# A change to a kernel

A Trainium2 kernel in raw Bass. Each change is traced through the code before it is run; then its result is given, and at the end why.

## The inputs

From the reference program:

~~~python
kernel_name = 'mk_conv_seq_d1_conv_nchw512_r2_6f6ea7'
_drawn_inputs = setup_inputs
def setup_inputs(seed: int=0):
    np.random.seed(seed)
    _w = jnp.asarray
    def _rec_inputs():
        import jax
        import jax.numpy as jnp
        _gk = jax.random.key(seed)
        x = 7.22e-05 + 1 * jax.random.normal(jax.random.fold_in(_gk, 1), (4, 256, 32, 32), jnp.float32)
        return x
    x = _rec_inputs()
    def _L0_conv_setup():
        import jax, jax.numpy as jnp
        import numpy as np
        N_HEADS = 4
        N_GROUPS = 32
        EPS = 1e-05
        def _group_norm(x, w, b):
            bsz, c, h, wd = x.shape
            xg = x.reshape(bsz, N_GROUPS, c // N_GROUPS, h, wd)
            mean = xg.mean(axis=(2, 3, 4), keepdims=True)
            var = xg.var(axis=(2, 3, 4), keepdims=True)
            xg = (xg - mean) * jax.lax.rsqrt(var + EPS)
            x = xg.reshape(bsz, c, h, wd)
            return x * w[None, :, None, None] + b[None, :, None, None]
        def _conv1x1(x, w, b):
            return jnp.einsum('bchw,oc->bohw', x, w) + b[None, :, None, None]
        key = jax.random.key(seed)
        ks = jax.random.split(key, 6)
        c = 256
        x = jax.random.normal(ks[0], (4, c, 32, 32), dtype=jnp.float32)
        s = 1.0 / np.sqrt(c)
        wq = jax.random.normal(ks[1], (c, c), dtype=jnp.float32) * s
        wk = jax.random.normal(ks[2], (c, c), dtype=jnp.float32) * s
        wv = jax.random.normal(ks[3], (c, c), dtype=jnp.float32) * s
        wp = jax.random.normal(ks[4], (c, c), dtype=jnp.float32) * s
        zeros = jnp.zeros((c,), dtype=jnp.float32)
        return {'x': x, 'gn_w': jnp.ones((c,), dtype=jnp.float32), 'gn_b': zeros, 'wq': wq, 'bq': zeros, 'wk': wk, 'bk': zeros, 'wv': wv, 'bv': zeros, 'wp': wp, 'bp': zeros}
    _L0_conv_all = _L0_conv_setup()
    _L0_conv_in = {k: v for k, v in _L0_conv_all.items() if k in ('gn_w', 'gn_b', 'wq', 'bq', 'wk', 'bk', 'wv', 'bv', 'wp', 'bp')}
    del _L0_conv_all
    return {'x': x, 'L0_conv_gn_w': _L0_conv_in['gn_w'], 'L0_conv_gn_b': _L0_conv_in['gn_b'], 'L0_conv_wq': _L0_conv_in['wq'], 'L0_conv_bq': _L0_conv_in['bq'], 'L0_conv_wk': _L0_conv_in['wk'], 'L0_conv_bk': _L0_conv_in['bk'], 'L0_conv_wv': _L0_conv_in['wv'], 'L0_conv_bv': _L0_conv_in['bv'], 'L0_conv_wp': _L0_conv_in['wp'], 'L0_conv_bp': _L0_conv_in['bp']}
def setup_inputs(seed=0):
    import zlib
    import numpy as np
    out = dict(_drawn_inputs(seed))
    spreads = {'L0_conv_gn_w': (1.0, 0.2),
     'L0_conv_gn_b': (0.0, 0.1),
     'L0_conv_bq': (0.0, 0.8),
     'L0_conv_bk': (0.0, 0.8),
     'L0_conv_bv': (0.0, 0.1),
     'L0_conv_bp': (0.0, 0.1)}
    factors = {}
    for name, (base, spread) in spreads.items():
        noise = np.random.default_rng([zlib.crc32(name.encode()), seed]).standard_normal(out[name].shape)
        drawn = base * np.exp(spread * noise) if base else spread * noise
        out[name] = jnp.asarray(drawn.astype(out[name].dtype))
    for name, factor in factors.items():
        out[name] = (out[name] * factor).astype(out[name].dtype)
    return out
~~~

## The kernel

This version passes the check below.

~~~python
from contextlib import ExitStack
import concourse.bass as bass
from concourse import mybir
F32 = mybir.dt.float32
F16 = mybir.dt.float16
ALU = mybir.AluOpType
ACT = mybir.ActivationFunctionType
AX = mybir.AxisListType
def attention_block(nc, x, gn_w, gn_b, wq, bq, wk, bk, wv, bv, wp, bp, out):
    B, C, IH, IW = x.shape
    HW = IH * IW
    P = 128
    HEADS = 4
    D = C // HEADS
    GROUP = C // 32
    CT = C // P
    NK = HW // P
    HALF = HW // 2
    QT = HALF // P
    UNITS = HEADS * 2
    SPU = 4
    CPS = NK // SPU
    SLOTS = UNITS * SPU
    TOTAL = B * SLOTS
    LAG = 4
    TAIL = LAG + 9
    MX_AHEAD = 6
    MXJ = 2 * QT + 1
    PR = 8
    PB = 3
    PV = D + 1
    EPS = 1e-5
    Z_SCALE = 512.0
    W_SCALE = 1024.0
    QKV_SCALE = 32.0
    M_SCALE = QKV_SCALE * QKV_SCALE
    O_SCALE = 128.0
    P_LOG = 8.317766166719343
    SM_SCALE = D ** -0.5
    x_v = x.rearrange("b (t p) h w -> b p t (h w)", p=P)
    out_v = out.rearrange("b (t p) h w -> b p t (h w)", p=P)
    JOBS = {0: ("k", 1, 1, 0), 1: ("y", 0, 0, -1), 2: ("q", 1, 1, 0), 3: ("y", 1, 0, -1), 4: ("mean", 0, 0, 1),
            5: ("o", 1, 1, -1), 7: ("y", 0, 1, -1), 8: ("var", 0, 0, 1), 9: ("y", 1, 1, -1), 10: ("v", 1, 0, 0),
            12: ("v", 1, 1, 0), 14: ("o", 0, 0, 0), 17: ("k", 0, 0, 1), 18: ("k", 0, 1, 1), 19: ("q", 0, 0, 1),
            20: ("q", 0, 1, 1), 21: ("o", 0, 1, 0), 23: ("v", 0, 0, 1), 25: ("v", 0, 1, 1), 27: ("k", 1, 0, 1),
            28: ("q", 1, 0, 1), 29: ("o", 1, 0, 0)}
    TAIL_JOBS = {0: ("y", 0, 0, -1), 2: ("y", 1, 0, -1), 4: ("o", 1, 1, -1), 5: ("y", 0, 1, -1), 6: ("y", 1, 1, -1)}
    FIRST_JOBS = [("q", 0, 0), ("k", 0, 0), ("k", 0, 1), ("q", 0, 1), ("k", 1, 0), ("q", 1, 0)]
    FIRST_IMAGE = {4: ("v", 0, 1, 0), 6: ("mean", 0, 0, 1)}
    MAX_AFTER = ((), (), ((0, 0), (0, 1)), ((0, 2), (0, 3)), ((0, 4), (0, 5)), ((0, 6), (0, 7)))
    WARM = 6
    LONG = ("k", "q", "v", "y")
    ctx = ExitStack()
    with ctx:
        def sb(name, shape, dt=F32):
            return ctx.enter_context(nc.sbuf_tensor(name, shape, dt))
        def sem(name):
            return ctx.enter_context(nc.semaphore(name))
        ident = sb("ident", [P, P])
        group_avg = sb("group_avg", [P, P])
        w_in = {n: sb(f"w_in_{n}", [P, CT, C]) for n in "kqvp"}
        w_hi = {n: sb(f"w_hi_{n}", [P, CT, C], F16) for n in "kqvp"}
        w_lo = {n: sb(f"w_lo_{n}", [P, CT, C], F16) for n in "kqvp"}
        vec_rows = sb("vec_rows", [6 * CT, P])
        vec_cols = sb("vec_cols", [P, 6 * CT])
        vec = {n: vec_cols[:, CT * m:CT * (m + 1)] for m, n in enumerate(("gn_w", "gn_b", "k", "q", "v", "p"))}
        bias_s = {n: sb(f"bias_s_{n}", [P, CT]) for n in "kq"}
        beta_z = sb("beta_z", [P, CT])
        bv_o = sb("bv_o", [P, CT])
        xin = sb("xin", [P, CT, HW])
        bn = sb("bn", [P, CT, 2, 6])
        mv = sb("mv", [P, CT, 2])
        gmean = sb("gmean", [P, CT])
        dev = sb("dev", [P, CT])
        dev2 = sb("dev2", [P, CT])
        gvar = sb("gvar", [P, CT])
        veps = sb("veps", [P, CT])
        expo = sb("expo", [P, CT])
        eps = sb("eps", [P, CT])
        first_use = sb("first_use", [P, CT])
        rstd = sb("rstd", [P, CT])
        rstd_g = sb("rstd_g", [P, CT])
        z_a = sb("z_a", [P, CT])
        z_m = sb("z_m", [P, CT])
        z_b = sb("z_b", [P, CT])
        z_hi = sb("z_hi", [P, CT, HW], F16)
        z_lo = sb("z_lo", [P, CT, HW], F16)
        e32 = {n: sb(f"e32_{n}", [P, 2, HALF]) for n in "kq"}
        kq_hi = {n: sb(f"st_hi_{n}", [P, HW], F16) for n in "kq"}
        kq_lo = {n: sb(f"st_lo_{n}", [P, HW], F16) for n in "kq"}
        k_both = sb("k_both", [P, HEADS, HW], F16)
        q_twice = sb("q_twice", [P, HEADS, HW], F16)
        k_one = sb("k_one", [D + 1, HEADS, HW], F16)
        q_max = sb("q_max", [D + 1, HEADS, HW], F16)
        v_hi = sb("v_hi", [P, CT, NK, 2, PV], F16)
        v_lo = sb("v_lo", [P, CT, NK, 2, D], F16)
        mx8 = sb("mx8", [P, 2, QT, 2])
        mx4 = sb("mx4", [P, 2, QT])
        shift_row = sb("shift_row", [QT, 2, P], F16)
        p32 = sb("p32", [P, PB, CPS * HALF])
        p_hi = sb("p_hi", [P, PR, CPS, HALF], F16)
        p_lo = sb("p_lo", [P, PR, CPS, HALF], F16)
        rden = sb("rden", [P, 2, QT])
        o32 = sb("o32", [P, 2, QT, P])
        oT_hi = sb("oT_hi", [P, CT, HW], F16)
        oT_lo = sb("oT_lo", [P, CT, HW], F16)
        y32 = sb("y32", [P, CT, HW])
        xres = sb("xres", [P, CT, HW])
        def pb(name, n=1):
            return ctx.enter_context(nc.psum_tensor(name, [P, 512 * n], F32))
        st = [pb("st0", 2), pb("st1", 2)]
        mxb = [pb("mx0"), pb("mx1")]
        pv = pb("pv")
        gen = pb("gen")
        weight_banks = [st[1][:, 0:512], st[1][:, 512:1024], mxb[0], mxb[1]]
        first_banks = [st[0][:, 0:512], st[0][:, 512:1024], st[1][:, 0:512], st[1][:, 512:1024],
                       st[0][:, 0:512], st[0][:, 512:1024]]
        pv_v = pv[:, 0:QT * PV].rearrange("p (t n) -> p t n", n=PV)
        s_w = {n: sem(f"s_w_{n}") for n in "kqvp"}
        s_vec = sem("s_vec")
        s_xin = [sem(f"s_xin{t}") for t in range(CT)]
        s_x0 = [[sem(f"s_x0_{t}{j}") for j in range(2)] for t in range(CT)]
        s_xres = sem("s_xres")
        s_const = sem("s_const")
        s_cfill = sem("s_cfill")
        s_vecT = sem("s_vecT")
        s_cols = sem("s_cols")
        s_col_sc = sem("s_col_sc")
        s_wT = sem("s_wT")
        s_whi = sem("s_whi")
        s_wlo = sem("s_wlo")
        s_mv = sem("s_mv")
        s_gmean = sem("s_gmean")
        s_dev = sem("s_dev")
        s_gvar = sem("s_gvar")
        s_za = sem("s_za")
        s_zhi = sem("s_zhi")
        s_zlo = [sem(f"s_zlo{t}") for t in range(CT)]
        s_rstd = sem("s_rstd")
        s_z0_32 = sem("s_z0_32")
        s_z0_hi = sem("s_z0_hi")
        s_z0_lo = sem("s_z0_lo")
        s_gen_full = sem("s_gen_full")
        s_e32 = {n: sem(f"s_e32_{n}") for n in "kq"}
        s_hi = {n: sem(f"s_hi_{n}") for n in "kqvo"}
        s_lo = {n: sem(f"s_lo_{n}") for n in "kqvo"}
        s_dup = {n: sem(f"s_dup_{n}") for n in "kq"}
        s_first = [sem(f"s_first{h}") for h in range(2)]
        s_first_q1 = sem("s_first_q1")
        s_mx_full = sem("s_mx_full")
        s_mx_free = sem("s_mx_free")
        s_shift = sem("s_shift")
        s_shift_dma = sem("s_shift_dma")
        s_st = sem("s_st")
        s_exp = sem("s_exp")
        s_plo_dve = sem("s_plo_dve")
        s_plo_pool = sem("s_plo_pool")
        s_pv = sem("s_pv")
        s_o32 = sem("s_o32")
        s_y = sem("s_y")
        s_yx = sem("s_yx")
        s_out = sem("s_out")
        s_ones = sem("s_ones")
        block = ctx.enter_context(nc.Block())
        def wait(eng, s, v):
            if v > 0:
                eng.wait_ge(s, v)
        def place(G):
            return divmod(G, SLOTS)
        def job_at(G):
            b, g = place(G)
            table = TAIL_JOBS if b == B else {**JOBS, **FIRST_IMAGE} if b == 0 else JOBS
            if G < 0 or g not in table:
                return None
            kind, i, j, rel = table[g]
            return (kind, i, j, b + rel) if 0 <= b + rel < B else None
        def tail_bank(G):
            return st[0][:, 0:512] if G == TOTAL + max(TAIL_JOBS) else gen
        def nth(i, j, b):
            return 4 * b + 2 * i + j
        def slot_of(G):
            return G if 0 <= G < TOTAL else None
        def maxima_at(G):
            U, n = divmod(G + MX_AHEAD, SPU)
            return (U, 2 * n) if U < B * UNITS else None
        def mx_part(U, j):
            return (j % QT, j // QT) if U < 2 else (j // 2, j % 2)
        def shift_at(G):
            return (G + 2) // SPU if G % SPU == 2 and (G + 2) // SPU < B * UNITS else None
        def long_at(G):
            todo = job_at(G)
            return todo is not None and todo[0] in LONG
        def unit(U):
            b, u = divmod(U, UNITS)
            return b, 2 * (u // 4) + u % 2, (u // 2) % 2
        def lo_on_dve(G):
            return G % 2 == 0
        def wait_p_lo(eng, G):
            wait(eng, s_plo_dve if lo_on_dve(G) else s_plo_pool, G // 2 + 1)
        def halves(j):
            return slice(j * HALF, (j + 1) * HALF)
        def v_rows(tile, i, j):
            return tile[:, i, 4 * j:4 * j + 4, :, 0:D].rearrange("p c h d -> p (c h) d")
        def p_full(G):
            tile = st[G % 2][:, :] if lo_on_dve(G) else p32[:, G // 2 % PB, :]
            return tile.rearrange("p (c n) -> p c n", n=HALF)
        def then_drain(eng, ins):
            eng.drain()
        def about_group_mean(eng, b):
            wait(eng, s_gmean, b + 1)
            wait(eng, s_mv, b + 1)
            then_drain(eng, eng.tensor_tensor(dev[:, :], mv[:, :, 0], gmean[:, :], ALU.subtract))
            then_drain(eng, eng.tensor_tensor(dev[:, :], dev[:, :], dev[:, :], ALU.mult))
            eng.tensor_tensor(dev2[:, :], dev[:, :], mv[:, :, 1], ALU.add).then_inc(s_dev, 1)
        def z_low(eng, b, t):
            wait(eng, s_zhi, CT * (b - 1) + t + 1)
            eng.tensor_tensor(z_lo[:, t, :], xin[:, t, :], z_hi[:, t, :], ALU.subtract).then_inc(s_zlo[t], 1)
        def wait_z(eng, b, j=1):
            if b == 0:
                wait(eng, s_z0_lo, CT * (j + 1))
            else:
                for t in range(CT):
                    wait(eng, s_zlo[t], b)
        def low_kq(eng, kind, i, j, b):
            wait(eng, s_hi[kind], nth(i, j, b) + 1)
            eng.tensor_tensor(kq_lo[kind][:, halves(j)], e32[kind][:, j, :], kq_hi[kind][:, halves(j)],
                              ALU.subtract).then_inc(s_lo[kind], 1)
        @block.sync
        def _(sp):
            for t in range(CT):
                for j in range(2):
                    sp.dma_start(xin[:, t, halves(j)], x_v[0, :, t, halves(j)]).then_inc(s_x0[t][j], 16)
            for n, w in (("q", wq), ("k", wk), ("v", wv), ("p", wp)):
                sp.dma_start(w_in[n][:, :, :], w.rearrange("(t p) c -> p t c", p=P)).then_inc(s_w[n], 16)
            def load_next(b, t):
                wait_z(sp, b - 1)
                sp.dma_start(xin[:, t, :], x_v[b, :, t, :]).then_inc(s_xin[t], 16)
            def dup(n, p, b, h, signal):
                wait(sp, (s_lo if n == "k" else s_hi)[n], nth(p, 1, b) + 1)
                top, second = (k_both, kq_lo[n]) if n == "k" else (q_twice, kq_hi[n])
                rows = slice(h * D, (h + 1) * D)
                sp.dma_start(top[0:D, 2 * p + h, :], kq_hi[n][rows, :]).then_inc(signal, 16)
                sp.dma_start(top[D:P, 2 * p + h, :], second[rows, :]).then_inc(signal, 16)
            def dup_low(n, p, b, signal):
                wait(sp, s_lo[n], nth(p, 1, b) + 1)
                dst, src = (k_one, kq_hi[n]) if n == "k" else (q_max, kq_lo[n])
                for h in range(2):
                    sp.dma_start(dst[0:D, 2 * p + h, :], src[h * D:(h + 1) * D, :]).then_inc(signal, 16)
            def dup_all(n, p, b):
                for h in range(2):
                    dup(n, p, b, h, s_dup[n])
                dup_low(n, p, b, s_dup[n])
            def shift_to_row(U):
                _, head, half = unit(U)
                wait(sp, s_mx_free, MXJ * (U + 1))
                sp.dma_start(q_max[D:D + 1, head, halves(half)], shift_row[:, U % 2, :]).then_inc(s_shift_dma, 16)
            def store(b, j):
                for i in range(CT):
                    wait(sp, s_yx, 4 * b + 2 * j + i + 1)
                    sp.dma_start(out_v[b, :, i, halves(j)], y32[:, i, halves(j)]).then_inc(s_out, 16)
            def slot(G):
                b, g = place(G)
                U = shift_at(G)
                if U is not None:
                    shift_to_row(U)
                if g == 2 and b < B:
                    dup_all("k", 1, b)
                if g == 4 and b < B:
                    dup_all("q", 1, b)
                if b > 0 and g == (5 if b < B else 3):
                    store(b - 1, 0)
                if b > 0 and g == (11 if b < B else 7):
                    store(b - 1, 1)
                if g in (17, 18) and b + 2 < B:
                    load_next(b + 2, g - 17)
                if g == 27 and b < B:
                    wait(sp, s_yx, 4 * b)
                    sp.dma_start(xres[:, :, :], x_v[b]).then_inc(s_xres, 16)
                if g == 21 and b + 1 < B:
                    dup_all("k", 0, b + 1)
                if g == 22 and b + 1 < B:
                    dup_all("q", 0, b + 1)
            def first_twice(h, j):
                wait(sp, s_hi["q"], j + 1)
                for rows in (slice(0, D), slice(D, P)):
                    sp.dma_start(q_twice[rows, h, halves(j)], kq_hi["q"][h * D:(h + 1) * D, halves(j)])\
                      .then_inc(s_first_q1 if j else s_first[h], 16)
            def first_low(h, j):
                wait(sp, s_lo["q"], j + 1)
                sp.dma_start(q_max[0:D, h, halves(j)], kq_lo["q"][h * D:(h + 1) * D, halves(j)])\
                  .then_inc(s_first_q1 if j else s_first[h], 16)
            def first_keys(h):
                rows = slice(h * D, (h + 1) * D)
                wait(sp, s_hi["k"], 2)
                sp.dma_start(k_both[0:D, h, :], kq_hi["k"][rows, :]).then_inc(s_first[h], 16)
                sp.dma_start(k_one[0:D, h, :], kq_hi["k"][rows, :]).then_inc(s_first[h], 16)
                wait(sp, s_lo["k"], 2)
                sp.dma_start(k_both[D:P, h, :], kq_lo["k"][rows, :]).then_inc(s_first[h], 16)
            for h in range(2):
                first_twice(h, 0)
            for h in range(2):
                first_keys(h)
                first_low(h, 0)
            shift_to_row(0)
            for t in range(CT):
                load_next(1, t)
            for h in range(2):
                first_twice(h, 1)
                first_low(h, 1)
            for signal in s_first:
                sp.wait_ge(signal, 16 * 6)
            sp.sem_inc(s_dup["k"], 16 * 6)
            sp.wait_ge(s_first_q1, 16 * 6)
            sp.sem_inc(s_dup["q"], 16 * 6)
            for G in range(TOTAL + TAIL):
                slot(G)
            sp.wait_ge(s_out, 16 * 4 * B)
        @block.tensor
        def _(pe):
            held = []
            def bank_empty():
                if not held:
                    return
                kind, i, j, b = held.pop()
                if kind in "kq":
                    wait(pe, s_e32[kind], nth(i, j, b) + 1)
                elif kind in "vo":
                    wait(pe, s_lo[kind], nth(i, j, b) + 1)
                elif kind == "y":
                    wait(pe, s_y, 4 * b + i + 2 * j + 1)
                else:
                    wait(pe, {"mean": s_gmean, "var": s_gvar}[kind], b + 1)
            def parts(dst, lhs, rhs, first=True):
                for t in range(CT):
                    (lh, ll), (rh, rl) = lhs(t), rhs(t)
                    for n, (a, c) in enumerate(((lh, rh), (lh, rl), (ll, rh))):
                        yield nc.tensor.matmul(dst, a, c, start=first and t == 0 and n == 0,
                                               stop=t == CT - 1 and n == 2, skip_group_check=True)
            def job(kind, i, j, b, bank=gen):
                if kind in "kqv":
                    wait_z(pe, b, j)
                if kind == "mean":
                    wait(pe, s_mv, b + 1)
                if kind == "var":
                    wait(pe, s_dev, b + 1)
                if kind == "o":
                    wait(pe, s_o32, UNITS * b + 4 * i + 2 * j + 2)
                if kind == "y":
                    wait(pe, s_lo["o"], nth(1, j, b) + 1)
                if bank is gen:
                    bank_empty()
                half = halves(j)
                o = slice(i * P, (i + 1) * P)
                if kind in "kq":
                    for mm in parts(bank[:, :], lambda t: (w_hi[kind][:, t, o], w_lo[kind][:, t, o]),
                                    lambda t: (z_hi[:, t, half], z_lo[:, t, half])):
                        last = mm
                if kind == "v":
                    for c in range(4):
                        k = slice((4 * j + c) * P, (4 * j + c + 1) * P)
                        for mm in parts(bank[:, c * P:(c + 1) * P], lambda t: (z_hi[:, t, k], z_lo[:, t, k]),
                                        lambda t: (w_hi["v"][:, t, o], w_lo["v"][:, t, o]), first=c == 0):
                            last = mm
                if kind == "y":
                    for mm in parts(bank[:, :], lambda t: (w_hi["p"][:, t, o], w_lo["p"][:, t, o]),
                                    lambda t: (oT_hi[:, t, half], oT_lo[:, t, half])):
                        last = mm
                if kind == "o":
                    for q in range(QT):
                        last = nc.tensor.transpose(bank[:, q * P:(q + 1) * P], o32[:, j, q, :], ident[:, :])
                if kind == "mean":
                    last = nc.tensor.matmul(bank[:, 0:CT], group_avg[:, :], mv[:, :, 0], start=True, stop=True)
                if kind == "var":
                    last = nc.tensor.matmul(bank[:, 0:CT], group_avg[:, :], dev2[:, :], start=True, stop=True)
                last.then_inc(s_gen_full, 1)
                if bank is gen:
                    held.append((kind, i, j, b))
            def maximum(U, j):
                _, head, half = unit(U)
                wait(pe, s_mx_free, MXJ * U + j - 1)
                tile, part = mx_part(U, j)
                q = half * HALF + tile * P
                nc.tensor.matmul(mxb[(MXJ * U + j) % 2][:, :], q_twice[:, head, q:q + P], k_both[:, head, halves(part)],
                                 start=True, stop=True).then_inc(s_mx_full, 1)
            def shift_transpose(U):
                n = MXJ * U + MXJ - 1
                wait(pe, s_mx_free, n - 1)
                wait(pe, s_shift, U + 1)
                nc.tensor.transpose(mxb[n % 2][0:QT, 0:P], mx4[:, U % 2, :], ident[:, :]).then_inc(s_mx_full, 1)
            def scores(G):
                U, s = divmod(G, SPU)
                _, head, half = unit(U)
                q = halves(half)
                if s == 0:
                    wait(pe, s_shift_dma, 16 * (U + 1))
                if lo_on_dve(G) and G > 1:
                    wait_p_lo(pe, G - 2)
                else:
                    wait(pe, s_exp, G - 1)
                for c in range(CPS):
                    k = slice((CPS * s + c) * P, (CPS * s + c + 1) * P)
                    dst = st[G % 2][:, c * HALF:(c + 1) * HALF]
                    nc.tensor.matmul(dst, k_both[:, head, k], q_twice[:, head, q], start=True, stop=False)
                    last = nc.tensor.matmul(dst, k_one[:, head, k], q_max[:, head, q], start=False, stop=True)
                last.then_inc(s_st, 1)
            def weigh(G):
                U, s = divmod(G, SPU)
                b, head, _ = unit(U)
                wait_p_lo(pe, G)
                if s == 0:
                    wait(pe, s_o32, U)
                if U % 4 == 0 and s % 2 == 0:
                    wait(pe, s_lo["v"], U // 2 + 1 + s // 2)
                for c in range(CPS):
                    k = CPS * s + c
                    vh, vl = v_hi[:, head // 2, k, head % 2, :], v_lo[:, head // 2, k, head % 2, :]
                    for q in range(QT):
                        qs = slice(q * P, (q + 1) * P)
                        hi, lo = p_hi[:, G % PR, c, qs], p_lo[:, G % PR, c, qs]
                        nc.tensor.matmul(pv_v[:, q, :], hi, vh, start=k == 0 and q == 0,
                                         stop=False, skip_group_check=True)
                        nc.tensor.matmul(pv_v[:, q, 0:D], hi, vl, start=False, stop=False, skip_group_check=True)
                        last = nc.tensor.matmul(pv_v[:, q, :], lo, vh, start=False,
                                                stop=k == NK - 1, skip_group_check=True)
                last.then_inc(s_pv, 1)
            def slot(G):
                if G < TOTAL:
                    scores(G)
                done, top, todo, old = shift_at(G), maxima_at(G), job_at(G), slot_of(G - LAG)
                early = done is not None and long_at(G)
                if early:
                    job(*todo)
                if done is not None:
                    shift_transpose(done)
                if top:
                    U, n = top
                    if n == 0 and (U % 4 == 0 or U == 2):
                        for kind in "kq":
                            wait(pe, s_dup[kind], 16 * 6 * (U // 4 + 1))
                    if (U, n) == (1, 4):
                        pe.wait_ge(s_first[1], 16 * 6)
                    maximum(U, n)
                if todo and not early:
                    job(*todo, tail_bank(G))
                if early and old is not None:
                    weigh(old)
                if top:
                    maximum(U, n + 1)
                if old is not None and not early:
                    weigh(old)
            def transpose_weights(m, n):
                pe.wait_ge(s_w[n], 16)
                for t in range(CT):
                    for o in range(CT):
                        last = nc.tensor.transpose(weight_banks[m][:, t * C + o * P:t * C + (o + 1) * P],
                                                   w_in[n][:, o, t * P:(t + 1) * P], ident[:, :])
                last.then_inc(s_wT, 1)
            def first_maximum(U, j):
                half, rows = halves(j // QT), slice(U * D, (U + 1) * D)
                wait(pe, s_hi["q"], 1)
                wait(pe, s_hi["k"], j // QT + 1)
                wait(pe, s_mx_free, MXJ * U + j - 1)
                q = j % QT * P
                nc.tensor.matmul(mxb[(MXJ * U + j) % 2][:, :], kq_hi["q"][rows, q:q + P], kq_hi["k"][rows, half],
                                 start=True, stop=True).then_inc(s_mx_full, 1)
            pe.wait_ge(s_const, 2)
            pe.wait_ge(s_vec, 16 * 6)
            nc.tensor.transpose(pv[:, 0:6 * CT], vec_rows[:, :], ident[0:6 * CT, 0:6 * CT]).then_inc(s_vecT, 1)
            job("mean", 0, 0, 0)
            transpose_weights(0, "q")
            job("var", 0, 0, 0)
            for m, n in ((1, "k"), (2, "v"), (3, "p")):
                transpose_weights(m, n)
            pe.wait_ge(s_cols, 1)
            for n in range(WARM):
                nc.tensor.matmul(pv[:, 0:P], ident[:, :], group_avg[:, :], start=True, stop=True)
            for n, ((kind, i, j), bank) in enumerate(zip(FIRST_JOBS, first_banks)):
                pe.wait_ge(s_wlo, {"q": 1, "k": 2, "v": 3}[kind])
                if n >= 4:
                    pe.wait_ge(*((s_e32["q"], 1), (s_e32["k"], 1))[n - 4])
                job(kind, i, j, 0, bank)
                if n == 2:
                    pe.wait_ge(s_wlo, 4)
                for U, j in MAX_AFTER[n]:
                    first_maximum(U, j)
                if n == 5:
                    shift_transpose(0)
            for j in range(2):
                first_maximum(1, j)
            job("v", 0, 0, 0)
            for j in range(2, 4):
                first_maximum(1, j)
            pe.wait_ge(s_e32["k"], 3)
            pe.wait_ge(s_e32["q"], 3)
            pe.wait_ge(s_first[0], 16 * 6)
            pe.wait_ge(s_ones, 2)
            for G in range(TOTAL + TAIL):
                slot(G)
        @block.scalar
        def _(act):
            filled = [0]
            for m, a in enumerate((gn_w, gn_b, bk, bq, bv, bp)):
                act.dma_start(vec_rows[CT * m:CT * (m + 1), :], a.rearrange("(t p) -> t p", p=P)).then_inc(s_vec, 16)
            act.wait_ge(s_const, 2)
            nc.scalar.activation(first_use[:, :], eps[:, :], ACT.Exp)
            def bank_full():
                filled[0] += 1
                act.wait_ge(s_gen_full, filled[0])
            def job(kind, i, j, b, bank=gen):
                bank_full()
                if kind in "kq":
                    wait(act, s_lo[kind], nth(i, j, b) - 1)
                    nc.scalar.activation(e32[kind][:, j, :], bank[:, :], ACT.Identity, bias=bias_s[kind][:, i:i + 1],
                                         scale=QKV_SCALE / (Z_SCALE * W_SCALE)).then_inc(s_e32[kind], 1)
                if kind == "v":
                    nc.scalar.activation(v_rows(v_hi, i, j), bank[:, :].rearrange("p (n d) -> p n d", d=D), ACT.Copy,
                                         scale=QKV_SCALE / (Z_SCALE * W_SCALE)).then_inc(s_hi["v"], 1)
                if kind == "o":
                    nc.scalar.activation(oT_hi[:, i, halves(j)], bank[:, :], ACT.Identity, bias=bv_o[:, i:i + 1])\
                      .then_inc(s_hi["o"], 1)
                if kind == "y":
                    wait(act, s_out, 64 * b)
                    nc.scalar.activation(y32[:, i, halves(j)], bank[:, :], ACT.Identity,
                                         bias=vec["p"][:, i:i + 1], scale=1.0 / (O_SCALE * W_SCALE)).then_inc(s_y, 1)
                if kind == "mean":
                    nc.scalar.activation(gmean[:, :], bank[:, 0:CT], ACT.Copy).then_inc(s_gmean, 1)
                if kind == "var":
                    nc.scalar.activation(gvar[:, :], bank[:, 0:CT], ACT.Copy).then_inc(s_gvar, 1)
            def exponent(G):
                scores = st[G % 2][:, :].rearrange("p (c n) -> p c n", n=HALF)
                wait(act, s_st, G + 1)
                wait(act, s_pv, G + 1 - PR)
                nc.scalar.activation(p_hi[:, G % PR, :, :], scores, ACT.Exp, scale=SM_SCALE / M_SCALE)
                if not lo_on_dve(G) and G >= 2 * PB:
                    wait_p_lo(act, G - 2 * PB)
                nc.scalar.activation(p_full(G), scores, ACT.Exp, scale=SM_SCALE / M_SCALE).then_inc(s_exp, 1)
            def slot(G):
                b, g = place(G)
                if G < TOTAL:
                    exponent(G)
                todo = job_at(G)
                if todo:
                    job(*todo, tail_bank(G))
                if g in (13, 14) and b + 1 < B:
                    z_high(b + 1, g - 13)
            def z_high(b, t):
                wait(act, s_za, b + 1)
                for dst in (z_hi, xin):
                    last = nc.scalar.activation(dst[:, t, :], xin[:, t, :], ACT.Identity, bias=z_b[:, t:t + 1],
                                                scale=z_a[:, t:t + 1])
                last.then_inc(s_zhi, 1)
            def split_weights(m):
                act.wait_ge(s_wT, m + 1)
                nc.scalar.activation(w_hi["qkvp"[m]][:, :, :], weight_banks[m].rearrange("p (t o) -> p t o", t=CT),
                                     ACT.Copy, scale=W_SCALE).then_inc(s_whi, 1)
            job("mean", 0, 0, 0)
            split_weights(0)
            job("var", 0, 0, 0)
            split_weights(1)
            split_weights(2)
            for j in range(2):
                for t in range(CT):
                    act.wait_ge(s_z0_32, CT * j + t + 1)
                    nc.scalar.activation(z_hi[:, t, halves(j)], xin[:, t, halves(j)], ACT.Copy).then_inc(s_z0_hi, 1)
            split_weights(3)
            act.wait_ge(s_col_sc, 4)
            for (kind, i, j), bank in zip(FIRST_JOBS, first_banks):
                job(kind, i, j, 0, bank)
            job("v", 0, 0, 0)
            for G in range(TOTAL + TAIL):
                slot(G)
        @block.vector
        def _(dve):
            def then(ins):
                dve.drain()
            def row_max(U, j):
                wait(dve, s_mx_full, MXJ * U + j + 1)
                tile, part = mx_part(U, j)
                nc.vector.reduce_max(mx8[:, U % 2, tile, part:part + 1], mxb[(MXJ * U + j) % 2][:, :], AX.X)\
                  .then_inc(s_mx_free, 1)
            def join_max(U):
                wait(dve, s_mx_free, MXJ * U + 2 * QT)
                nc.vector.reduce_max(mx4[:, U % 2, :], mx8[:, U % 2, :, :], AX.X)\
                  .then_inc(s_shift, 1)
            def row_out(U):
                n = MXJ * U + MXJ - 1
                wait(dve, s_mx_full, n + 1)
                wait(dve, s_shift_dma, 16 * (U - 1))
                nc.vector.tensor_scalar(shift_row[:, U % 2, :], mxb[n % 2][0:QT, 0:P], -1.0 / M_SCALE,
                                        P_LOG / SM_SCALE, ALU.mult, ALU.add).then_inc(s_mx_free, 1)
            def low(kind, i, j, b):
                wait(dve, s_hi[kind], nth(i, j, b) + 1)
                if kind == "v":
                    hi, lo, scale = v_rows(v_hi, i, j), v_rows(v_lo, i, j), QKV_SCALE / (Z_SCALE * W_SCALE)
                    full = gen[:, :].rearrange("p (n d) -> p n d", d=D)
                else:
                    hi, lo, scale = oT_hi[:, i, halves(j)], oT_lo[:, i, halves(j)], bv_o[:, i:i + 1]
                    full = gen[:, :]
                nc.vector.scalar_tensor_tensor(out=lo, in0=full, scalar=scale, in1=hi,
                                               op0=ALU.mult if kind == "v" else ALU.add, op1=ALU.subtract)\
                  .then_inc(s_lo[kind], 1)
            def p_low(G):
                wait(dve, s_exp, G + 1)
                nc.vector.tensor_tensor(p_lo[:, G % PR, :, :], p_full(G), p_hi[:, G % PR, :, :], ALU.subtract)\
                  .then_inc(s_plo_dve, 1)
            def normalise(U):
                _, head, half = unit(U)
                wait(dve, s_pv, SPU * (U + 1))
                then(nc.vector.reciprocal(rden[:, U % 2, :], pv_v[:, :, D]))
                nc.vector.tensor_tensor(o32[:, half, :, (U % 2) * D:(U % 2 + 1) * D], pv_v[:, :, 0:D],
                                        rden[:, U % 2, :].unsqueeze(2).to_broadcast([P, QT, D]), ALU.mult)\
                  .then_inc(s_o32, 1)
            def channel_stats(b, t):
                wait(dve, s_xin[t], 16 * b)
                for n in range(2):
                    if b == 0:
                        wait(dve, s_x0[t][n], 16)
                    then(nc.vector.bn_stats(bn[:, t, n, :], xin[:, t, n * 512:(n + 1) * 512]))
                ins = nc.vector.bn_aggr(mv[:, t, :], bn[:, t, :, :].rearrange("p n s -> p (n s)"))
                if t == CT - 1:
                    ins.then_inc(s_mv, 1)
            def residual(i, j, b):
                wait(dve, s_y, 4 * b + i + 2 * j + 1)
                wait(dve, s_xres, 16 * (b + 1))
                nc.vector.tensor_tensor(y32[:, i, halves(j)], y32[:, i, halves(j)], xres[:, i, halves(j)], ALU.add)\
                  .then_inc(s_yx, 1)
            def slot(G):
                b, g = place(G)
                s = G % SPU
                old = slot_of(G - LAG - 1)
                if old is not None and old % SPU == SPU - 1:
                    normalise(old // SPU)
                done, top = shift_at(G), maxima_at(G)
                early = done is not None and long_at(G)
                if slot_of(G - 1) is not None and lo_on_dve(G - 1):
                    p_low(G - 1)
                U, n = top or (None, None)
                todo = job_at(G - 1)
                if early and todo and todo[0] in "vo":
                    low(*todo)
                if done is not None:
                    row_out(done)
                if top:
                    row_max(U, n)
                if not early and todo and todo[0] in "vo":
                    low(*todo)
                if todo and todo[0] == "y" and G > TOTAL:
                    residual(*todo[1:])
                if top:
                    row_max(U, n + 1)
                if top and n == 2 * QT - 2:
                    join_max(U)
                if b + 1 < B and g in ((1, 3) if b == 0 else (0, 2)):
                    channel_stats(b + 1, g // 2)
            def split_weights(m):
                wait(dve, s_whi, m + 1)
                nc.vector.scalar_tensor_tensor(out=w_lo["qkvp"[m]][:, :, :],
                                               in0=weight_banks[m].rearrange("p (t o) -> p t o", t=CT), scalar=W_SCALE,
                                               in1=w_hi["qkvp"[m]][:, :, :], op0=ALU.mult, op1=ALU.subtract)\
                  .then_inc(s_wlo, 1)
            def first_z(j):
                for t in range(CT):
                    nc.vector.tensor_scalar(xin[:, t, halves(j)], xin[:, t, halves(j)], z_a[:, t:t + 1],
                                            z_b[:, t:t + 1], ALU.mult, ALU.add).then_inc(s_z0_32, 1)
            def first_z_low(j):
                for t in range(CT):
                    wait(dve, s_z0_hi, CT * j + t + 1)
                    nc.vector.tensor_tensor(z_lo[:, t, halves(j)], xin[:, t, halves(j)], z_hi[:, t, halves(j)],
                                            ALU.subtract).then_inc(s_z0_lo, 1)
            nc.vector.memset(v_hi[:, :, :, :, D], QKV_SCALE / O_SCALE).then_inc(s_ones, 1)
            for t in range(CT):
                channel_stats(0, t)
            dve.wait_ge(s_vecT, 1)
            nc.vector.tensor_copy(vec_cols[:, :], pv[:, 0:6 * CT]).then_inc(s_cols, 1)
            dve.wait_ge(s_cols, 1)
            for dst, n, scale in ((beta_z, "gn_b", Z_SCALE), (bias_s["q"], "q", QKV_SCALE),
                                  (bias_s["k"], "k", QKV_SCALE), (bv_o, "v", O_SCALE)):
                nc.vector.tensor_scalar(dst[:, :], vec[n], scale, None, ALU.mult).then_inc(s_col_sc, 1)
            about_group_mean(dve, 0)
            split_weights(0)
            dve.wait_ge(s_rstd, 1)
            nc.vector.tensor_tensor(rstd_g[:, :], rstd[:, :], vec["gn_w"], ALU.mult)
            then(nc.vector.tensor_tensor(z_a[:, :], rstd[:, :], rstd[:, :], ALU.mult))
            then(nc.vector.scalar_tensor_tensor(out=z_a[:, :], in0=z_a[:, :], scalar=-0.5 * Z_SCALE, in1=veps[:, :],
                                                op0=ALU.mult, op1=ALU.mult))
            then(nc.vector.scalar_tensor_tensor(out=z_a[:, :], in0=z_a[:, :], scalar=1.5 * Z_SCALE, in1=rstd_g[:, :],
                                                op0=ALU.add, op1=ALU.mult))
            then(nc.vector.tensor_tensor(z_m[:, :], gmean[:, :], z_a[:, :], ALU.mult))
            nc.vector.tensor_tensor(z_b[:, :], beta_z[:, :], z_m[:, :], ALU.subtract).then_inc(s_za, 1)
            wait(dve, s_za, 1)
            first_z(0)
            split_weights(1)
            first_z(1)
            first_z_low(0)
            first_z_low(1)
            split_weights(2)
            split_weights(3)
            low_kq(dve, "k", 0, 0, 0)
            row_max(0, 0)
            for j in range(1, MXJ - 1):
                row_max(0, j)
            join_max(0)
            row_out(0)
            for j in range(2):
                row_max(1, j)
            low("v", 0, 0, 0)
            for j in range(2, 4):
                row_max(1, j)
            for G in range(TOTAL + TAIL):
                slot(G)
        @block.gpsimd
        def _(pool):
            def then(ins):
                pool.drain()
            def first_rstd(b):
                wait(pool, s_gvar, b + 1)
                then(nc.gpsimd.tensor_tensor(veps[:, :], gvar[:, :], eps[:, :], ALU.add))
                nc.gpsimd.tensor_tensor(rstd[:, :], veps[:, :], expo[:, :], ALU.pow).then_inc(s_rstd, 1)
            def norm_factors(b):
                first_rstd(b)
                pool.drain()
                then(nc.gpsimd.tensor_tensor(z_a[:, :], rstd[:, :], rstd[:, :], ALU.mult))
                then(nc.gpsimd.tensor_tensor(z_a[:, :], z_a[:, :], veps[:, :], ALU.mult))
                then(nc.gpsimd.tensor_scalar(z_a[:, :], z_a[:, :], -0.5 * Z_SCALE, 1.5 * Z_SCALE, ALU.mult, ALU.add))
                then(nc.gpsimd.tensor_tensor(z_a[:, :], z_a[:, :], rstd[:, :], ALU.mult))
                then(nc.gpsimd.tensor_tensor(z_a[:, :], z_a[:, :], vec["gn_w"], ALU.mult))
                then(nc.gpsimd.tensor_tensor(z_m[:, :], gmean[:, :], z_a[:, :], ALU.mult))
                nc.gpsimd.tensor_tensor(z_b[:, :], beta_z[:, :], z_m[:, :], ALU.subtract).then_inc(s_za, 1)
            def high(kind, i, j, b):
                wait(pool, s_e32[kind], nth(i, j, b) + 1)
                wait(pool, s_dup[kind], 16 * 6 * (2 * b + i))
                if (i, b) == (1, 0):
                    wait(pool, s_mx_full, MXJ + 4)
                nc.gpsimd.tensor_copy(kq_hi[kind][:, halves(j)], e32[kind][:, j, :]).then_inc(s_hi[kind], 1)
            def residual(i, j, b):
                wait(pool, s_y, 4 * b + i + 2 * j + 1)
                wait(pool, s_xres, 16 * (b + 1))
                nc.gpsimd.tensor_tensor(y32[:, i, halves(j)], y32[:, i, halves(j)], xres[:, i, halves(j)], ALU.add)\
                  .then_inc(s_yx, 1)
            def p_low(G):
                wait(pool, s_exp, G + 1)
                nc.gpsimd.tensor_tensor(p_lo[:, G % PR, :, :], p_full(G), p_hi[:, G % PR, :, :], ALU.subtract)\
                  .then_inc(s_plo_pool, 1)
            def slot(G):
                b, g = place(G)
                todo = job_at(G - 1)
                if todo and todo[0] in "kq":
                    high(*todo)
                    low_kq(pool, *todo)
                if slot_of(G - 1) is not None and not lo_on_dve(G - 1):
                    p_low(G - 1)
                if todo and todo[0] == "y" and G <= TOTAL:
                    residual(*todo[1:])
                if todo and todo[0] == "mean":
                    about_group_mean(pool, b + 1)
                if todo and todo[0] == "var":
                    norm_factors(b + 1)
                if b + 1 < B and g in (14, 15):
                    z_low(pool, b + 1, g - 14)
            nc.gpsimd.memset(ident[:, :], 0.0).then_inc(s_cfill, 1)
            nc.gpsimd.memset(group_avg[:, :], 1.0 / GROUP).then_inc(s_cfill, 1)
            nc.gpsimd.memset(expo[:, :], -0.5).then_inc(s_cfill, 1)
            nc.gpsimd.memset(eps[:, :], EPS).then_inc(s_cfill, 1)
            pool.wait_ge(s_cfill, 4)
            nc.gpsimd.affine_select(out=ident[:, :], in_=ident[:, :], compare_op=ALU.not_equal, fill=1.0, base=0,
                                    pattern=[[-1, P]], channel_multiplier=1).then_inc(s_const, 1)
            blocks = group_avg[:, :].rearrange("p (g n) -> p g n", n=GROUP)
            then(nc.gpsimd.affine_select(out=blocks, in_=blocks, compare_op=ALU.is_ge, fill=0.0, base=0,
                                         pattern=[[-GROUP, P // GROUP], [0, GROUP]], channel_multiplier=1))
            nc.gpsimd.affine_select(out=blocks, in_=blocks, compare_op=ALU.is_ge, fill=0.0, base=GROUP - 1,
                                    pattern=[[GROUP, P // GROUP], [0, GROUP]], channel_multiplier=-1)\
              .then_inc(s_const, 1)
            pool.drain()
            nc.gpsimd.memset(k_one[D:D + 1, :, :], M_SCALE).then_inc(s_ones, 1)
            pool.drain()
            first_rstd(0)
            high("q", 0, 0, 0)
            high("k", 0, 0, 0)
            high("k", 0, 1, 0)
            wait(pool, s_lo["k"], 1)
            low_kq(pool, "k", 0, 1, 0)
            low_kq(pool, "q", 0, 0, 0)
            high("q", 0, 1, 0)
            low_kq(pool, "q", 0, 1, 0)
            for kind in "kq":
                high(kind, 1, 0, 0)
                low_kq(pool, kind, 1, 0, 0)
            for G in range(TOTAL + TAIL):
                slot(G)
_INS = ["x", "L0_conv_gn_w", "L0_conv_gn_b", "L0_conv_wq", "L0_conv_bq", "L0_conv_wk", "L0_conv_bk",
        "L0_conv_wv", "L0_conv_bv", "L0_conv_wp", "L0_conv_bp"]
def kernel(**inputs):
    import numpy as _np
    import concourse.bacc as _bacc
    from concourse import mybir as _mybir
    from concourse.bass_utils import run_bass_kernel_spmd as _run
    nc = _bacc.Bacc("TRN2", target_bir_lowering=False, num_devices=1)
    arrays, args = {}, []
    for name in _INS:
        a = _np.ascontiguousarray(inputs[name])
        arrays[f"in_{name}_dram"] = a
        args.append(nc.dram_tensor(f"in_{name}_dram", a.shape, _mybir.dt.from_np(a.dtype), kind="ExternalInput").ap())
    shape = inputs["x"].shape
    args.append(nc.dram_tensor("out_0_dram", shape, _mybir.dt.float32, kind="ExternalOutput").ap())
    attention_block(nc, *args)
    r = _run(nc, [arrays], core_ids=[0])
    return r.results[0]["out_0_dram"]
~~~

## The check

Each version is built for the chip and then run in the instruction-level simulator with its race detector on. The run must end, and the outputs must be finite and agree with the reference within bounds. A version can fail by a data race, a semaphore race, a deadlock, NaN or inf, wrong values, a read of memory that it has not written, or a refusal by the build. The simulator fills memory that was never written with NaN and refuses most reads of bytes that still belong to an earlier tile. The race detector takes semaphore waits and drains, with what follows from them, as order. Queue order serves between TensorE's matmuls and transposes, except in the row-tile case below; on another engine it does not order a compute instruction's write after an earlier compute instruction's read, whatever the distance. It also counts as data races, when nothing orders them, two engines on one PSUM bank and 32-partition quadrant, reads included; two matmuls from different row tiles of one tiling mode into one bank and quadrant; and two Pool instructions in which different Q7 cores both read or both write the same 16 partitions, the cores being counted from each operand's start partition. A wait on an engine's compute instruction covers its earlier compute instructions. Most reads of SBUF or PSUM bytes last written under another tensor's name are refused, padding included.

## Change 1, to the kernel above

~~~diff
--- before.py
+++ after.py
@@ -157,7 +157,8 @@
         s_plo_pool = sem("s_plo_pool")
         s_pv = sem("s_pv")
         s_o32 = sem("s_o32")
-        s_y = sem("s_y")
+        s_y_full = sem("s_y_full")
+        s_xb = sem("s_xb")
         s_yx = sem("s_yx")
         s_out = sem("s_out")
         s_ones = sem("s_ones")
@@ -327,7 +328,7 @@
                 elif kind in "vo":
                     wait(pe, s_lo[kind], nth(i, j, b) + 1)
                 elif kind == "y":
-                    wait(pe, s_y, 4 * b + i + 2 * j + 1)
+                    wait(pe, s_yx, 4 * b + i + 2 * j + 1)
                 else:
                     wait(pe, {"mean": s_gmean, "var": s_gvar}[kind], b + 1)
             def parts(dst, lhs, rhs, first=True):
@@ -372,7 +373,7 @@
                     last = nc.tensor.matmul(bank[:, 0:CT], group_avg[:, :], mv[:, :, 0], start=True, stop=True)
                 if kind == "var":
                     last = nc.tensor.matmul(bank[:, 0:CT], group_avg[:, :], dev2[:, :], start=True, stop=True)
-                last.then_inc(s_gen_full, 1)
+                last.then_inc(s_y_full if kind == "y" else s_gen_full, 1)
                 if bank is gen:
                     held.append((kind, i, j, b))
             def maximum(U, j):
@@ -507,6 +508,8 @@
                 filled[0] += 1
                 act.wait_ge(s_gen_full, filled[0])
             def job(kind, i, j, b, bank=gen):
+                if kind == "y":
+                    return
                 bank_full()
                 if kind in "kq":
                     wait(act, s_lo[kind], nth(i, j, b) - 1)
@@ -518,10 +521,6 @@
                 if kind == "o":
                     nc.scalar.activation(oT_hi[:, i, halves(j)], bank[:, :], ACT.Identity, bias=bv_o[:, i:i + 1])\
                       .then_inc(s_hi["o"], 1)
-                if kind == "y":
-                    wait(act, s_out, 64 * b)
-                    nc.scalar.activation(y32[:, i, halves(j)], bank[:, :], ACT.Identity,
-                                         bias=vec["p"][:, i:i + 1], scale=1.0 / (O_SCALE * W_SCALE)).then_inc(s_y, 1)
                 if kind == "mean":
                     nc.scalar.activation(gmean[:, :], bank[:, 0:CT], ACT.Copy).then_inc(s_gmean, 1)
                 if kind == "var":
@@ -619,11 +618,13 @@
                 ins = nc.vector.bn_aggr(mv[:, t, :], bn[:, t, :, :].rearrange("p n s -> p (n s)"))
                 if t == CT - 1:
                     ins.then_inc(s_mv, 1)
-            def residual(i, j, b):
-                wait(dve, s_y, 4 * b + i + 2 * j + 1)
-                wait(dve, s_xres, 16 * (b + 1))
-                nc.vector.tensor_tensor(y32[:, i, halves(j)], y32[:, i, halves(j)], xres[:, i, halves(j)], ALU.add)\
-                  .then_inc(s_yx, 1)
+            def finish(i, j, b, bank):
+                wait(dve, s_y_full, 4 * b + i + 2 * j + 1)
+                wait(dve, s_xb, CT * b + i + 1)
+                wait(dve, s_out, 64 * b)
+                nc.vector.scalar_tensor_tensor(out=y32[:, i, halves(j)], in0=bank[:, :],
+                                               scalar=1.0 / (O_SCALE * W_SCALE), in1=xres[:, i, halves(j)],
+                                               op0=ALU.mult, op1=ALU.add).then_inc(s_yx, 1)
             def slot(G):
                 b, g = place(G)
                 s = G % SPU
@@ -644,8 +645,8 @@
                     row_max(U, n)
                 if not early and todo and todo[0] in "vo":
                     low(*todo)
-                if todo and todo[0] == "y" and G > TOTAL:
-                    residual(*todo[1:])
+                if todo and todo[0] == "y":
+                    finish(*todo[1:], tail_bank(G - 1))
                 if top:
                     row_max(U, n + 1)
                 if top and n == 2 * QT - 2:
@@ -732,11 +733,10 @@
                 if (i, b) == (1, 0):
                     wait(pool, s_mx_full, MXJ + 4)
                 nc.gpsimd.tensor_copy(kq_hi[kind][:, halves(j)], e32[kind][:, j, :]).then_inc(s_hi[kind], 1)
-            def residual(i, j, b):
-                wait(pool, s_y, 4 * b + i + 2 * j + 1)
+            def add_bias(b, i):
                 wait(pool, s_xres, 16 * (b + 1))
-                nc.gpsimd.tensor_tensor(y32[:, i, halves(j)], y32[:, i, halves(j)], xres[:, i, halves(j)], ALU.add)\
-                  .then_inc(s_yx, 1)
+                nc.gpsimd.tensor_scalar(xres[:, i, :], xres[:, i, :], vec["p"][:, i:i + 1], None, ALU.add)\
+                  .then_inc(s_xb, 1)
             def p_low(G):
                 wait(pool, s_exp, G + 1)
                 nc.gpsimd.tensor_tensor(p_lo[:, G % PR, :, :], p_full(G), p_hi[:, G % PR, :, :], ALU.subtract)\
@@ -749,14 +749,14 @@
                     low_kq(pool, *todo)
                 if slot_of(G - 1) is not None and not lo_on_dve(G - 1):
                     p_low(G - 1)
-                if todo and todo[0] == "y" and G <= TOTAL:
-                    residual(*todo[1:])
                 if todo and todo[0] == "mean":
                     about_group_mean(pool, b + 1)
                 if todo and todo[0] == "var":
                     norm_factors(b + 1)
                 if b + 1 < B and g in (14, 15):
                     z_low(pool, b + 1, g - 14)
+                if b < B and g in (29, 31):
+                    add_bias(b, (g - 29) // 2)
             nc.gpsimd.memset(ident[:, :], 0.0).then_inc(s_cfill, 1)
             nc.gpsimd.memset(group_avg[:, :], 1.0 / GROUP).then_inc(s_cfill, 1)
             nc.gpsimd.memset(expo[:, :], -0.5).then_inc(s_cfill, 1)
~~~

### Trace

1. The hunks, in order.
 - Semaphores: `s_y` goes; `s_y_full` and `s_xb` come in.
 - TensorE `bank_empty`: for a held "y", the wait moves from `s_y` to `s_yx`, same count `4 * b + i + 2 * j + 1`.
 - TensorE `job`: a "y" job now increments `s_y_full`, not `s_gen_full`.
 - ScalarE `job`: returns at once for "y"; its `y32` activation and its `s_out` wait go.
 - VectorE: `residual` becomes `finish`, which reads `gen` (or `st[0][:, 0:512]`) and `xres`, writes `y32` and increments `s_yx`.
 - VectorE `slot`: `finish` is called for every "y", in the place where `residual` stood.
 - Pool: `residual` becomes `add_bias`, in place on `xres`, incrementing `s_xb`; called at g = 29 and 31.

2. `s_gen_full` counts. ScalarE counts with `filled[0] += 1` inside `bank_full()`, and the new `return` stands before it. TensorE adds nothing to `s_gen_full` for "y". Both sides therefore skip the same jobs and the count stays matched. `s_y_full` is raised in TensorE job order (0,0), (1,0), (0,1), (1,1) at g = 1, 3, 7, 9, and also in `TAIL_JOBS` at 0, 2, 5, 6, so `4b + i + 2j + 1` gives 1, 2, 3, 4 for b = 0. This closes.

3. Is `xres` ordered? The DMA at g = 27 waits `s_yx` >= 4b, so every `finish` of image b-1 has read the old contents. `add_bias(b, i)` waits `s_xres` >= 16(b+1). `finish` waits `s_xb` >= `CT * b + i + 1`; Pool raises it to 2b+1 at g = 29 and 2b+2 at g = 31. The next DMA follows `finish`, which follows `s_xb`. No gap is left.

4. Is `vec["p"]` written before Pool reads it? `vec_cols` is written by VectorE under `s_cols`. By slot 29 Pool has waited on `s_e32` in `high`; ScalarE produced that after `act.wait_ge(s_col_sc, 4)`, which VectorE raises after `dve.wait_ge(s_cols, 1)`. Ordered.

5. Operands. `finish` has one PSUM tensor input, `bank`, and one SBUF input, `xres`, with an immediate scalar. The Trainium skill's PSUM page allows VectorE at most one tensor input from PSUM, so this is legal. The Pool `tensor_scalar` touches SBUF only, with an fp32 [P, 1] scalar. The arithmetic is gen * scale + (x + bp), the old sum regrouped.

6. `y32` reuse. `finish` waits `s_out` >= 64b. Each image has four stores of 16, so the stores of images before b have completed before `y32` is overwritten. Closed.

7. Does the new VectorE producer of `s_yx` come early enough for `bank_empty`? For image 0, `job_at(1)` gives rel -1 and hence None, so no "y" runs. The first is at G = 33 (b = 1, g = 1): ("y", 0, 0, 0).
 - TensorE slot 33: 33 % 4 = 1, so `shift_at(33)` is None. The "y" job goes into `gen`, raises `s_y_full` to 1, and `held` becomes ("y", 0, 0, 0).
 - TensorE slot 34: 34 % 4 = 2, so `shift_at(34)` = 36 // 4 = 9, below 32. `job_at(34)` is ("q", 1, 1, 1), and "q" is in `LONG`, so `early` is true.

8. TensorE order in slot 34: `scores(34)`, then `if early: job(*todo)`, then `shift_transpose(9)`, then `maximum(10, 0)`. The "q" job uses `gen`, so it calls `bank_empty()`, which pops ("y", 0, 0, 0) and runs `wait(pe, s_yx, 1)`. TensorE stays there until VectorE has executed `finish(0, 0, 0, gen)`.

9. VectorE order. `finish` belongs to slot 34 too, since `todo = job_at(G - 1)` = `job_at(33)`. In that slot:
 - `normalise`: slot 34 - 5 = 29, and 29 % 4 = 1, so none.
 - `p_low(33)`: 33 is odd, so it goes to Pool.
 - `if early and todo and todo[0] in "vo"`: the kind is "y", so nothing runs.
 - `if done is not None: row_out(done)`: `row_out(9)`.
 - `row_max(10, 0)`.
 - only then `finish(0, 0, 0, gen)`.

10. What does `row_out(9)` wait for? n = 9 * 9 + 8 = 89, so `wait(dve, s_mx_full, 90)`. Units 0 to 8 give 81 increments. Unit 9's eight maxima are issued in slots 30 to 33 (for example `maxima_at(30)` = divmod(36, 4) = (9, 0)), making 89. The 90th is `shift_transpose(9)`, in TensorE slot 34 behind the "q" job. No other instruction raises `s_mx_full` in between, because `maximum(10, 0)` is later still.

11. Could `s_yx` reach 1 some other way? Its only producer is now `finish`; the Pool `residual` that raised it is deleted, and no earlier "y" has been issued. The old wait was on `s_y`, raised by ScalarE in its own slot 33 job, which depended on no `row_out`. The existing `early` branch on VectorE runs `low` before `row_out` for "v" and "o", which releases `gen` in that situation, but "y" is not in that test.

12. The ring is therefore: TensorE "q" job waits for `s_yx` 1; `finish` sits behind `row_out(9)` in VectorE's queue; `row_out(9)` waits for `s_mx_full` 90; `shift_transpose(9)` sits behind the "q" job in TensorE's stream. The Trainium skill's PSUM page describes the VectorE queue as strict FIFO and says matmuls start in program order, so neither side can step past its wait.

13. Remaining places. "y" at g = 3 is followed by g = 4 "mean", which is not early. "y" at g = 9 is followed by g = 10, ("v", 1, 0, 0): 10 % 4 = 2 and "v" is in `LONG`, so the same ring would form there. In the tail, `shift_at` is None past the last units. Nothing before slot 33 changes apart from `add_bias(0, 0)` at slot 29 and `add_bias(0, 1)` at slot 31, which step 3 closed.

14. Weighing: new bytes, counts and operands are in order, and no race was found ahead of slot 34. The circular wait at G = 34 depends only on program order and is met on every schedule. The forecast is that the run stops with TensorE and VectorE waiting on each other at the start of image 1.

Verdict before the run: it deadlocks (chance of passing: 2 in 100).

### Result

The version deadlocked.

~~~text
DeadlockException: Deadlock detected!
simulate(): machine quiescent with 17 timeline(s) still parked — deadlock:
  Core 0: DVE waits for PE, PE waits for DVE.
  Core 0: DVE is stuck at I-7049 (EventSemaphore, just before kernel.py:588): s_mx_full (Sem148) is 89 and must be >= 90. PE I-1872 (Matmult, kernel.py:390) would add 1, but comes 7 instructions after I-1864, where PE is stuck; 198 more instructions would add to it.
  Core 0: PE is stuck at I-1864 (Matmult, kernel.py:338): s_yx (Sem160) is 0 and must be >= 1. DVE I-7055 (TensorScalarPtr, kernel.py:625) would add 1, but comes 4 instructions after I-7049, where DVE is stuck; 15 more instructions would add to it.
  Core 0: SP is stuck at I-161 (DMACopy, kernel.py:257): s_mx_free (Sem149) is 89 and must be >= 90. DVE I-7050 (TensorScalarPtr, kernel.py:588) would add 1, but comes 1 instruction after I-7049, where DVE is stuck; 198 more instr
~~~

## Trying a fix

Step 12's ring is the message: DVE at `s_mx_full` 89 of 90 is `row_out(9)`; PE at `s_yx` 0 of 1 is `bank_empty` in slot 34. An early slot needs `finish` before `row_out`, as `low` already has; this also mends step 13's g = 10.

~~~diff
--- before.py
+++ after.py
@@ -640,4 +640,6 @@
                 if early and todo and todo[0] in "vo":
                     low(*todo)
+                if early and todo and todo[0] == "y":
+                    finish(*todo[1:], tail_bank(G - 1))
                 if done is not None:
                     row_out(done)
@@ -646,5 +648,5 @@
                 if not early and todo and todo[0] in "vo":
                     low(*todo)
-                if todo and todo[0] == "y":
+                if not early and todo and todo[0] == "y":
                     finish(*todo[1:], tail_bank(G - 1))
                 if top:
~~~

`finish` now needs only the "y" matmuls of the previous TensorE slot, `s_xb` from slots 29 and 31, and finished stores, so `s_yx` rises before `row_out` waits. The two conditions exclude each other, so each "y" still counts once, in the same order. Slots 4 and 8 and the tail keep their place and have no shift to wait for. The remaining risk is a race in the new `xres` path that the deadlock hid; the traced waits cover it. Chance of passing: 92 in 100.

The patched version passed the check.

The pass confirms that the run ends with `finish` ahead of `row_out` in the early slots; the patched version was not run on a chip. The patch cures the fault, adds no wait, and leaves the change whole. Inside an early slot `row_out` now stands behind `finish`, so it also follows that call's waits. Both early places, after the "y" at g = 1 and at g = 9, are mended by one condition, and neither was tested alone.

## Why change 1 failed

The rule comes from the code: the instruction that releases a bank must not sit in queue order behind a wait that only work queued behind the wait for that release can satisfy. Before the change ScalarE's `y32` activation released the bank without depending on `row_out(9)`, the one that waits for slot 34's transpose. A chip would hang as well, since each engine's own stream holds it at its wait, and the Trainium skill's hang page lists unsatisfiable waits as a cause.

The trace in hindsight. The forecast before the run was right: the version deadlocked. Steps 8 to 10 decided it, and they hold. Step 11 rightly ruled out another source for `s_yx`, but its words "depended on no `row_out`" go too far: ScalarE's slot 33 job stood behind `exponent(33)`, whose scores follow TensorE's `s_shift_dma` wait for unit 8 and so `row_out(8)`. It did not depend on `row_out(9)`, which is what the ring needs.

The second ring of step 13, at g = 10, was never reached, because the failing run stopped earlier. It follows from the code alone, and the patched version orders that slot the same way as slot 34. The pass settles the doubts on `xres`, `y32` and the operands for the simulator.

To carry over. When the release of a shared PSUM bank moves to another engine, check in every slot, above all where the producer reorders its work (here `early`), that the new releasing instruction is not queued behind a wait for something the producer issues only after the bank is free.
